# Tensor-product matmuls of the edge loop rewritten as split high/low float32r products, with new staging buffers and semaphores

A Trainium2 kernel in raw Bass, reviewed for correctness before it was run.

## The reference

~~~python
import numpy as np
import jax
import jax.numpy as jnp
def _softmax(x, axis=-1):
    return jax.nn.softmax(x, axis=axis)
def _gelu(x):
    return jax.nn.gelu(x, approximate=True)
def _silu(x):
    return jax.nn.silu(x)
def _sigmoid(x):
    return jax.nn.sigmoid(x)
def _layernorm(x, axis=-1, eps=1e-05):
    m = jnp.mean(x, axis=axis, keepdims=True)
    v = jnp.var(x, axis=axis, keepdims=True)
    return (x - m) / jnp.sqrt(v + eps)
def _scatter_add(tgt, idx, src, axis=0):
    return tgt.at[idx].add(src)
def _segment_sum(src, seg, n):
    return jax.ops.segment_sum(src, seg, n)
kernel_name = 'mk_gnn_resnorm_d2_gnn_r8_bca2d2'
def setup_inputs(seed: int=0):
    np.random.seed(seed)
    _w = jnp.asarray
    def _rec_inputs():
        import jax
        import jax.numpy as jnp
        _gk = jax.random.key(seed)
        x = 8.953e-05 + 1 * jax.random.normal(jax.random.fold_in(_gk, 1), (12500, 64), jnp.float32)
        src = jax.random.randint(jax.random.fold_in(_gk, 2), (200000,), 0, 12500, jnp.int32)
        dst = jax.random.randint(jax.random.fold_in(_gk, 3), (200000,), 0, 12500, jnp.int32)
        _o = jnp.argsort(dst, stable=True)
        src = src[_o]
        dst = dst[_o]
        edge_attr_64 = 1.36993e-05 + 0.999972 * jax.random.normal(jax.random.fold_in(_gk, 11), (200000, 64), jnp.float32)
        edge_attr_9 = 0.000739051 + 0.999958 * jax.random.normal(jax.random.fold_in(_gk, 12), (200000, 9), jnp.float32)
        return (x, src, dst, edge_attr_64, edge_attr_9)
    x, src, dst, edge_attr_64, edge_attr_9 = _rec_inputs()
    def _L0_gnn_setup():
        import jax, jax.numpy as jnp
        import numpy as np
        N, E = (1250, 40000)
        D, S, HE = (64, 9, 64)
        H, DQK, DV = (8, 16, 16)
        OK, OV = (H * DQK, H * DV)
        EPS_BN = 1e-05
        def tensor_product(x_e, sh, w, C):
            acc = sh[:, 0:1] * (x_e @ C[:, 0, :])
            for s in range(1, S):
                acc = acc + sh[:, s:s + 1] * (x_e @ C[:, s, :])
            return acc * w
        def mlp2(x, w1, b1, w2, b2):
            return jax.nn.relu(x @ w1 + b1) @ w2 + b2
        key = jax.random.key(seed)
        ks = jax.random.split(key, 20)
        g = lambda k, shape, fan: jax.random.normal(k, shape, jnp.float32) / np.float32(np.sqrt(fan))
        return {'tfn_features': jax.random.normal(ks[0], (N, D), jnp.float32), 'edge_features': jax.random.normal(ks[1], (E, HE), jnp.float32), 'edge_sh': jax.random.normal(ks[2], (E, S), jnp.float32), 'Wq': g(ks[3], (D, OK), D), 'Cqk': g(ks[4], (D, S, OK), D * S), 'Cv': g(ks[5], (D, S, OV), D * S), 'k_w1': g(ks[6], (HE, HE), HE), 'k_b1': jnp.zeros((HE,), jnp.float32), 'k_w2': g(ks[7], (HE, OK), HE), 'k_b2': jnp.zeros((OK,), jnp.float32), 'v_w1': g(ks[8], (HE, HE), HE), 'v_b1': jnp.zeros((HE,), jnp.float32), 'v_w2': g(ks[9], (HE, OV), HE), 'v_b2': jnp.zeros((OV,), jnp.float32), 'W_out': g(ks[10], (OV, D), OV), 'W_self': g(ks[11], (D, D), D), 'gamma': jnp.ones((D,), jnp.float32), 'beta': jnp.zeros((D,), jnp.float32), 'edge_index': jax.random.randint(ks[12], (2, E), 0, N, dtype=jnp.int32)}
    _L0_gnn_all = _L0_gnn_setup()
    _L0_gnn_in = {k: v for k, v in _L0_gnn_all.items() if k in ('Wq', 'Cqk', 'Cv', 'k_w1', 'k_b1', 'k_w2', 'k_b2', 'v_w1', 'v_b1', 'v_w2', 'v_b2', 'W_out', 'W_self', 'gamma', 'beta')}
    del _L0_gnn_all
    def _L1_gnn_setup():
        import jax, jax.numpy as jnp
        import numpy as np
        N_NODES = 6250
        N_EDGES = 100000
        H_DIM = 64
        def scatter_mean(e, receiver, num_segments):
            sums = jax.ops.segment_sum(e, receiver, num_segments=num_segments)
            counts = jax.ops.segment_sum(jnp.ones((e.shape[0],), e.dtype), receiver, num_segments=num_segments)
            return sums / jnp.maximum(counts, 1.0)[:, None]
        key = jax.random.key(seed)
        ks = jax.random.split(key, 10)
        h = H_DIM
        v = jax.random.normal(ks[0], (N_NODES, h), dtype=jnp.float32)
        e = jax.random.normal(ks[1], (N_EDGES, h), dtype=jnp.float32)
        edge_index = jax.random.randint(ks[2], (2, N_EDGES), 0, N_NODES, dtype=jnp.int64)
        def glorot(k, shape):
            fan_in, fan_out = shape
            lim = np.sqrt(6.0 / (fan_in + fan_out)).astype(np.float32)
            return jax.random.uniform(k, shape, jnp.float32, -lim, lim)
        W0 = glorot(ks[3], (2 * h, h))
        b0 = jnp.zeros((h,), jnp.float32)
        W1 = glorot(ks[4], (h, h))
        b1 = jnp.zeros((h,), jnp.float32)
        W2 = glorot(ks[5], (h, h))
        b2 = jnp.zeros((h,), jnp.float32)
        return {'v': v, 'edge_index': edge_index, 'e': e, 'W0': W0, 'b0': b0, 'W1': W1, 'b1': b1, 'W2': W2, 'b2': b2}
    _L1_gnn_all = _L1_gnn_setup()
    _L1_gnn_in = {k: v for k, v in _L1_gnn_all.items() if k in ('W0', 'b0', 'W1', 'b1', 'W2', 'b2')}
    del _L1_gnn_all
    return {'x': x, 'src': src, 'dst': dst, 'edge_attr_64': edge_attr_64, 'edge_attr_9': edge_attr_9, 'L0_gnn_Wq': _L0_gnn_in['Wq'], 'L0_gnn_Cqk': _L0_gnn_in['Cqk'], 'L0_gnn_Cv': _L0_gnn_in['Cv'], 'L0_gnn_k_w1': _L0_gnn_in['k_w1'], 'L0_gnn_k_b1': _L0_gnn_in['k_b1'], 'L0_gnn_k_w2': _L0_gnn_in['k_w2'], 'L0_gnn_k_b2': _L0_gnn_in['k_b2'], 'L0_gnn_v_w1': _L0_gnn_in['v_w1'], 'L0_gnn_v_b1': _L0_gnn_in['v_b1'], 'L0_gnn_v_w2': _L0_gnn_in['v_w2'], 'L0_gnn_v_b2': _L0_gnn_in['v_b2'], 'L0_gnn_W_out': _L0_gnn_in['W_out'], 'L0_gnn_W_self': _L0_gnn_in['W_self'], 'L0_gnn_gamma': _L0_gnn_in['gamma'], 'L0_gnn_beta': _L0_gnn_in['beta'], 'L1_gnn_W0': _L1_gnn_in['W0'], 'L1_gnn_b0': _L1_gnn_in['b0'], 'L1_gnn_W1': _L1_gnn_in['W1'], 'L1_gnn_b1': _L1_gnn_in['b1'], 'L1_gnn_W2': _L1_gnn_in['W2'], 'L1_gnn_b2': _L1_gnn_in['b2']}
def reference(x, src, dst, edge_attr_64, edge_attr_9, L0_gnn_Wq, L0_gnn_Cqk, L0_gnn_Cv, L0_gnn_k_w1, L0_gnn_k_b1, L0_gnn_k_w2, L0_gnn_k_b2, L0_gnn_v_w1, L0_gnn_v_b1, L0_gnn_v_w2, L0_gnn_v_b2, L0_gnn_W_out, L0_gnn_W_self, L0_gnn_gamma, L0_gnn_beta, L1_gnn_W0, L1_gnn_b0, L1_gnn_W1, L1_gnn_b1, L1_gnn_W2, L1_gnn_b2):
    import jax
    import jax.numpy as jnp
    def _L0_gnn_ref(tfn_features, edge_features, edge_sh, Wq, Cqk, Cv, k_w1, k_b1, k_w2, k_b2, v_w1, v_b1, v_w2, v_b2, W_out, W_self, gamma, beta, edge_index):
        import jax, jax.numpy as jnp
        import numpy as np
        N, E = (1250, 40000)
        D, S, HE = (64, 9, 64)
        H, DQK, DV = (8, 16, 16)
        OK, OV = (H * DQK, H * DV)
        EPS_BN = 1e-05
        def tensor_product(x_e, sh, w, C):
            acc = sh[:, 0:1] * (x_e @ C[:, 0, :])
            for s in range(1, S):
                acc = acc + sh[:, s:s + 1] * (x_e @ C[:, s, :])
            return acc * w
        def mlp2(x, w1, b1, w2, b2):
            return jax.nn.relu(x @ w1 + b1) @ w2 + b2
        edge_dst, edge_src = (edge_index[0], edge_index[1])
        n = tfn_features.shape[0]
        q = (tfn_features @ Wq).reshape(n, H, DQK)
        x_dst = tfn_features[edge_dst]
        wk = mlp2(edge_features, k_w1, k_b1, k_w2, k_b2)
        wv = mlp2(edge_features, v_w1, v_b1, v_w2, v_b2)
        k = tensor_product(x_dst, edge_sh, wk, Cqk).reshape(-1, H, DQK)
        v = tensor_product(x_dst, edge_sh, wv, Cv).reshape(-1, H, DV)
        attn = jnp.einsum('ehd,ehd->eh', q[edge_src], k)
        amax = jax.ops.segment_max(attn, edge_src, num_segments=n)
        ex = jnp.exp(attn - amax[edge_src])
        denom = jax.ops.segment_sum(ex, edge_src, num_segments=n)
        alpha = ex / (denom[edge_src] + 1e-16)
        upd = jax.ops.segment_sum(v * alpha[..., None], edge_src, num_segments=n)
        upd = upd.reshape(n, OV) @ W_out
        out = tfn_features @ W_self + upd
        mu = out.mean(axis=0)
        var = out.var(axis=0)
        return (out - mu) * jax.lax.rsqrt(var + EPS_BN) * gamma + beta
    def _L1_gnn_ref(v, edge_index, e, W0, b0, W1, b1, W2, b2):
        import jax, jax.numpy as jnp
        import numpy as np
        N_NODES = 6250
        N_EDGES = 100000
        H_DIM = 64
        def scatter_mean(e, receiver, num_segments):
            sums = jax.ops.segment_sum(e, receiver, num_segments=num_segments)
            counts = jax.ops.segment_sum(jnp.ones((e.shape[0],), e.dtype), receiver, num_segments=num_segments)
            return sums / jnp.maximum(counts, 1.0)[:, None]
        receiver = edge_index[1]
        agg = scatter_mean(e, receiver, v.shape[0])
        x = jnp.concatenate([agg, v], axis=-1)
        x = jax.nn.relu(x @ W0 + b0)
        x = jax.nn.relu(x @ W1 + b1)
        x = x @ W2 + b2
        return x
    edge_index = jnp.stack([src, dst])
    x = _layernorm(x + _L0_gnn_ref(x, edge_attr_64, edge_attr_9, L0_gnn_Wq, L0_gnn_Cqk, L0_gnn_Cv, L0_gnn_k_w1, L0_gnn_k_b1, L0_gnn_k_w2, L0_gnn_k_b2, L0_gnn_v_w1, L0_gnn_v_b1, L0_gnn_v_w2, L0_gnn_v_b2, L0_gnn_W_out, L0_gnn_W_self, L0_gnn_gamma, L0_gnn_beta, edge_index), axis=-1)
    x = _layernorm(x + _L1_gnn_ref(x, edge_index, edge_attr_64, L1_gnn_W0, L1_gnn_b0, L1_gnn_W1, L1_gnn_b1, L1_gnn_W2, L1_gnn_b2), axis=-1)
    return x
_drawn_inputs = setup_inputs
def setup_inputs(seed=0):
    import zlib
    import numpy as np
    out = dict(_drawn_inputs(seed))
    spreads = {'L0_gnn_k_b1': (0.0, 0.1),
     'L0_gnn_k_b2': (0.0, 0.1),
     'L0_gnn_v_b1': (0.0, 0.1),
     'L0_gnn_v_b2': (0.0, 0.1),
     'L0_gnn_gamma': (1.0, 0.2),
     'L0_gnn_beta': (0.0, 0.1),
     'L1_gnn_b0': (0.0, 0.1),
     'L1_gnn_b1': (0.0, 0.1),
     'L1_gnn_b2': (0.0, 0.1)}
    factors = {}
    for name, (base, spread) in spreads.items():
        noise = np.random.default_rng([zlib.crc32(name.encode()), seed]).standard_normal(out[name].shape)
        drawn = base * np.exp(spread * noise) if base else spread * noise
        out[name] = jnp.asarray(drawn.astype(out[name].dtype))
    for name, factor in factors.items():
        out[name] = (out[name] * factor).astype(out[name].dtype)
    return out
~~~

## The kernel before

This version passed the check below.

Parts that the change does not touch are left out, as marked.

~~~python
from contextlib import ExitStack
import concourse.bass as bass
from concourse import mybir
fp32 = mybir.dt.float32
bf16 = mybir.dt.bfloat16
i32 = mybir.dt.int32
ALU = mybir.AluOpType
ACT = mybir.ActivationFunctionType
AX = mybir.AxisListType
P = 128
N, E, D, S, H, DH = 12500, 200000, 64, 9, 8, 16
O = H * DH
CH = 512
TC = CH // P
UN = 4
NC = -(-E // (CH * UN)) * UN
EP = NC * CH
EC = EP // P
NT = 100
NP = NT * P
NB = NT // TC
G = 5
ROWS_OK = N // NT
SR = 448
ST = (S + 1) // 2
RW = O + D + H
BIG = 1e30
EPS = 1e-5
assert SR * SR == EP and ROWS_OK * NT == N and NT % TC == 0
class Chunk:
# ... lines 31 to 34 left out
    def value(self):
        return self.i * UN + self.r
    def slot(self, n):
        return self.r % n
    def turn(self, n):
# ... lines 40 to 46 left out
def gnn_kernel(nc, xg, xT, idx, dnow, dbefore, shT, eT, Wq, Ctp, W1, b1, Wk2, Wv2, b2, Wout, Wself, gamma, beta,
               M0, mb0, M1, mb1, M2, mb2, bsel, hsel, ident, mean64, out):
    dram = lambda name, shape, dt: nc.dram_tensor(name, shape, dt, kind="Internal").ap()
    qtab = dram("qtab", (NP, O), fp32)
    newd = dram("newd", (EP,), bf16)
    shp = dram("shp", (3, S * EP), bf16)
    rows = dram("rows", (EP, RW), fp32)
    ctx = ExitStack()
    with ctx:
        def sb(name, shape, dt=fp32):
            return ctx.enter_context(nc.sbuf_tensor(name, shape, dt))
        def pb(name, shape, dt=fp32):
            return ctx.enter_context(nc.psum_tensor(name, shape, dt))
        def sem(name):
            return ctx.enter_context(nc.semaphore(name))
        wq = sb("wq", [D, O])
        ctp = sb("ctp", [P, ST, 2 * O])
        w1 = sb("w1", [D, P])
        b1c = sb("b1c", [P, 1])
        w2 = sb("w2", [P, 2, O])
        b2c = sb("b2c", [P, 2])
        wout = sb("wout", [O, P])
        wself = sb("wself", [D, P])
        gb = sb("gb", [D, 2])
        m0a = sb("m0a", [D, P])
        m0b = sb("m0b", [D, P])
        m1 = sb("m1", [D, P])
        m2 = sb("m2", [D, P])
        mb = sb("mb", [D, 3])
        bs = sb("bs", [3 * S, ST, P], bf16)
        hs = sb("hs", [P, P])
        idn = sb("idn", [P, P])
        mn = sb("mn", [D, P])
        epsc = sb("epsc", [P, 1])
        endn = sb("endn", [P, NT + 1])
        lasti = sb("lasti", [P, NT], i32)
        some = sb("some", [P, NT])
        inv = sb("inv", [P, NT])
        banks = [pb(f"bank{i}", [P, 512]) for i in range(8)]
        load = sem("load")
        pool_passed, sp_passed = sem("pool_passed"), sem("sp_passed")
        with ExitStack() as prep:
            ps = lambda name, shape, dt=fp32: prep.enter_context(nc.sbuf_tensor(name, shape, dt))
            xq = ps("xq", [D, G, CH])
            dcur = ps("dcur", [P, EC], i32)
            dprv = ps("dprv", [P, EC], i32)
            same = ps("same", [P, EC])
            neg = ps("neg", [P, EC], bf16)
            lastd = ps("lastd", [P, SR], i32)
            nodei = ps("nodei", [P, NT + 1], i32)
            nodef = ps("nodef", [P, NT + 1])
            rowf = ps("rowf", [P, NT + 1])
            rowi = ps("rowi", [P, NT + 1], i32)
            rslot = ps("rslot", [P, 2], i32)
            grow = ps("grow", [P, 2, SR], i32)
            cmpo = ps("cmpo", [P, SR])
            cmpo2 = ps("cmpo2", [P, 2, SR])
            inrow = ps("inrow", [P, NT + 1])
            tmpc = ps("tmpc", [P, NT + 1])
            shin = ps("shin", [P, 2, EC])
            shr = ps("shr", [P, EC])
            shm = ps("shm", [P, EC])
# ... lines 109 to 123 left out
            with nc.Block() as block:
                @block.sync
                def _(sp):
# ... lines 127 to 132 left out
                    for dst, src in ((ctp[:, :, :], Ctp), (w1[:, :], W1), (b1c[:, :], b1), (b2c[:, :], b2),
# ... lines 134 to 136 left out
                                     (bs[:, :, :], bsel), (hs[:, :], hsel), (idn[:, :], ident), (mn[:, :], mean64)):
                        sp.dma_start(dst, src).then_inc(load, 16)
                    sp.wait_ge(dve_done, 1)
                    sp.dma_start(w2[0:D, 0, :], Wk2).then_inc(load, 16)
                    sp.dma_start(w2[D:P, 1, :], Wv2).then_inc(load, 16)
                    sp.wait_ge(negd, 2)
                    sp.dma_start(newd.rearrange("(p c) -> p c", p=P), neg[:, :]).then_inc(negs, 16)
# ... lines 144 to 162 left out
                    turns_of(sp, NB // G, turn)
                    sp.wait_ge(load, 16 * 21)
                    sp.wait_ge(negs, 16)
                    sp.wait_ge(shs[0], 16 * 5)
# ... lines 167 to 170 left out
                def _(pe):
                    pe.wait_ge(loads2, 16 * 4)
                    def turn(i):
                        for j in range(G):
# ... lines 175 to 177 left out
                            for k in range(TC):
                                mm = nc.tensor.matmul(banks[j][:, k * O:(k + 1) * O], xq[:, j, k * P:(k + 1) * P],
                                                      wq[:, :], start=True, stop=True)
                            mm.then_inc(qd, 1)
                    turns_of(pe, NB // G, turn)
                @block.scalar
                def _(act):
                    def turn(i):
                        for j in range(G):
# ... lines 187 to 189 left out
                            nc.scalar.activation(qs[:, j, :, :], banks[j][:, :].rearrange("p (t o) -> p t o", t=TC),
                                                 ACT.Copy).then_inc(qe, 1)
                    turns_of(act, NB // G, turn)
                @block.gpsimd
# ... lines 194 to 214 left out
                @block.vector
                def _(dve):
                    v = nc.vector
                    step = sem("prep_step")
                    n = [0]
                    def done(ins):
                        ins.then_inc(step, 1)
                        n[0] += 1
                        dve.wait_ge(step, n[0])
                    v.memset(w2[:, :, :], 0.0).then_inc(dve_done, 1)
                    v.memset(epsc[:, :], EPS).then_inc(dve_done, 1)
                    dve.wait_ge(loads2, 16 * 4)
                    dve.wait_ge(nodes_made, 1)
                    done(v.tensor_copy(nodef[:, :], nodei[:, :]))
                    def turn(j):
                        if past(j):
                            dve.wait_ge(level1, j)
                        v.tensor_scalar(cmpo[:, :], lastd[:, :], nodef[:, bass.ds(j, 1)], 0.0, ALU.is_le, ALU.add,
                                        accum_out=rowf[:, bass.ds(j, 1)]).then_inc(level1, 1)
                    turns_of(dve, NT + 1, turn)
                    dve.wait_ge(level1, NT + 1)
                    v.tensor_copy(rowi[:, :], rowf[:, :]).then_inc(rows_counted, 1)
                    v.tensor_tensor(same[:, :], dcur[:, :], dprv[:, :], ALU.is_equal).then_inc(negd, 1)
                    dve.wait_ge(negd, 1)
                    v.tensor_scalar(neg[:, :], same[:, :], 1.0, BIG, ALU.subtract, ALU.mult).then_inc(negd, 1)
                    for s in range(S):
                        dve.wait_ge(shl[s % 2], 16 * (s // 2 + 1))
# ... lines 242 to 246 left out
                        dve.wait_ge(shd, c + 1)
                        v.tensor_tensor(shr[:, :], shin[:, k, :], shb[:, k, 0, :], ALU.subtract).then_inc(shd, 1)
                        dve.wait_ge(shd, c + 2)
                        v.tensor_copy(shb[:, k, 1, :], shr[:, :]).then_inc(shd, 1)
                        dve.wait_ge(shd, c + 3)
                        v.tensor_tensor(shb[:, k, 2, :], shr[:, :], shb[:, k, 1, :], ALU.subtract).then_inc(shd, 1)
                        dve.wait_ge(shd, c + 4)
                    def count_row(j, turn, s):
# ... lines 255 to 272 left out
                    done(v.tensor_scalar(some[:, :], inv[:, :], 1.0, None, ALU.min))
                    done(v.tensor_scalar(tmpc[:, 0:NT], inv[:, :], 1.0, None, ALU.max))
                    done(v.reciprocal(inv[:, :], tmpc[:, 0:NT]))
                    done(v.tensor_tensor(inv[:, :], inv[:, :], some[:, :], ALU.mult))
        with ExitStack() as main:
            ms = lambda name, shape, dt=fp32: main.enter_context(nc.sbuf_tensor(name, shape, dt))
            idx_all = ms("idx_all", [P, 2 * EC], i32)
            idxs = ms("idxs", [P, 2, 2 * TC], i32)
            gx = ms("gx", [P, 2, TC, 2 * D])
            gq = ms("gq", [P, 2, TC, O])
            v2 = ms("v2", [D + H, UN, CH])
            hp = ms("hp", [3 * S, UN, CH], bf16)
            nm = ms("nm", [P, UN, CH], bf16)
            xd = ms("xd", [P, 2, CH])
            hid = ms("hid", [P, 2, CH])
            wk = ms("wk", [P, 2, CH])
            wv = ms("wv", [P, 2, CH])
            z = ms("z", [P, 2, ST, CH])
            wkq = ms("wkq", [P, 2, CH])
            kq = ms("kq", [P, 2, CH])
            vv = ms("vv", [P, 2, CH])
            mx = ms("mx", [P, 2, CH + 1])
            mprev = ms("mprev", [P, 2, CH])
            argd = ms("argd", [P, 2, CH])
            argp = ms("argp", [P, 2, CH])
            prob = ms("prob", [P, 2, CH])
            dec = ms("dec", [P, 2, CH])
            d2 = ms("d2", [D + H, 2, CH])
            pv = ms("pv", [P, 2, CH])
            n1 = ms("n1", [P, 2, CH])
            n2 = ms("n2", [D + H, 2, CH])
            ot = ms("ot", [P, 2, TC, RW])
            pair = banks[0:2]
            sbank = banks[2:4]
            tpk, tpv, qbank, abank = banks[4:8]
            e_in = [sem(f"edges_in{i}") for i in range(UN)]
            h_in = [sem(f"harmonics_in{i}") for i in range(UN)]
            n_in = [sem(f"newd_in{i}") for i in range(UN)]
            x_in = [sem(f"x_gathered{i}") for i in range(2)]
            q_in = [sem(f"q_gathered{i}") for i in range(2)]
            o_out = [sem(f"rows_stored{i}") for i in range(2)]
            idx_in, idx_made = sem("idx_in"), sem("idx_made")
            pair_full, pair_free = sem("pair_full"), sem("pair_copied")
            shb_full, z_done = sem("shb_full"), sem("z_done")
            tpk_full, tpv_full, q_full, a_full = sem("tpk_full"), sem("tpv_full"), sem("q_full"), sem("attn_full")
            wkq_done, kq_done, v_done = sem("wkq_done"), sem("kq_done"), sem("v_done")
            m_done, mcol_done, argp_done = sem("max_done"), sem("maxcol_done"), sem("argp_done")
            mprev_done, argd_done = sem("mprev_done"), sem("argd_done")
            prob_done, prob2_done, dec_done, mask_done, dec2_done = (
                sem("prob_done"), sem("prob2_done"), sem("dec_done"), sem("mask_done"), sem("dec2_done"))
            pv_done, n1_done, n2_done = sem("pv_done"), sem("n1_done"), sem("n2_done")
            zeroed = sem("zeroed")
            X_, HID, WK, WV, ROWA, ROWB = range(6)
            def use(t, k):
                if isinstance(t.i, int):
                    n = t.value()
                    if n <= 0:
                        return 4 * (n + 1) + k
                    if n >= NC - 1:
                        return 6 * (NC - 1) + 2 + 2 * (n - NC + 1) + k - 4
# ... lines 333 to 347 left out
            with nc.Block() as block:
                @block.sync
                def _(sp):
                    sp.dma_start(idx_all[:, :], idx).then_inc(idx_in, 16)
                    sp.wait_ge(zeroed, 3)
                    def loads(c):
# ... lines 354 to 357 left out
                        if not first:
                            sp.wait_ge(n2_done, old.value() + 1)
                            sp.sem_inc(sp_passed, 1)
                            sp.wait_ge(shb_full, (old.value() + 1) * ST)
                            sp.sem_inc(sp_passed, 1)
                            sp.wait_ge(mprev_done, old.value() + 1)
                            sp.sem_inc(sp_passed, 1)
                            sp.wait_ge(mask_done, old.value() + 1)
                            sp.sem_inc(sp_passed, 1)
                        sp.dma_start(v2[0:D, s, :], eT[:, bass.ds(at, CH)]).then_inc(e_in[s], 16)
                        part = shp.rearrange("j (s e) -> (j s) e", s=S)
                        sp.dma_start(hp[:, s, :], part[:, bass.ds(at, CH)]).then_inc(h_in[s], 16)
                        sp.dma_start(nm[:, s, :], newd[bass.ds(at, CH)].partition_broadcast(P)).then_inc(n_in[s], 16)
                    def store(c):
# ... lines 372 to 387 left out
                def _(pool):
# ... lines 389 to 409 left out
                    def softmax_args(c):
                        s = c.slot(2)
                        n = c.value() + 1
                        pool.wait_ge(m_done, n)
                        pool.wait_ge(n_in[c.slot(UN)], 16 * (c.turn(UN) + 1))
                        if not (isinstance(c.i, int) and c.value() < 2):
                            pool.wait_ge(dec_done, n - 2)
# ... lines 417 to 419 left out
                        nc.gpsimd.tensor_tensor(argd[:, s, :], mprev[:, s, :], mx[:, s, 1:CH + 1],
                                                ALU.subtract).then_inc(argd_done, 1)
                    pool.wait_ge(idx_in, 16)
                    gathers(Chunk(0, 0))
# ... lines 424 to 430 left out
                def _(act):
                    def take(t, k):
                        n = use(t, k)
                        act.wait_ge(pair_full, n + 1)
                        return pair[k % 2]
                    def old(c, by):
                        return not (isinstance(c.i, int) and c.value() < by)
                    def step(t, front, mid, rear):
                        c = t + 1
                        if front:
                            s = c.slot(2)
                            bank = take(t, X_)
                            if old(c, 2):
                                act.wait_ge(z_done, (c.value() - 1) * ST)
                            nc.scalar.activation(xd[:, s, :], bank[:, :], ACT.Copy).then_inc(pair_free, 1)
                            bank = take(t, HID)
                            nc.scalar.activation(hid[:, s, :], bank[:, :], ACT.Relu, bias=b1c[:, 0:1]).then_inc(pair_free, 1)
                        if rear:
# ... lines 449 to 453 left out
                            nc.scalar.activation(prob[:, s, :], argp[:, s, :], ACT.Exp).then_inc(prob_done, 1)
                            nc.scalar.activation(v2[D:D + H, b.slot(UN), :], argp[D:D + H, s, :], ACT.Exp)\
                                .then_inc(prob2_done, 1)
                            act.wait_ge(n_in[b.slot(UN)], 16 * (b.turn(UN) + 1))
                            if old(b, 2):
                                act.wait_ge(n2_done, n - 2)
                            nc.scalar.activation(d2[0:D, s, :], nm[0:D, b.slot(UN), :], ACT.Relu, bias=1.0)\
                                .then_inc(mask_done, 1)
                            act.wait_ge(argd_done, n)
                            if old(b, 2):
                                act.wait_ge(n1_done, n - 2)
                            nc.scalar.activation(dec[:, s, :], argd[:, s, :], ACT.Exp).then_inc(dec_done, 1)
                            nc.scalar.activation(d2[D:D + H, s, :], argd[D:D + H, s, :], ACT.Exp).then_inc(dec2_done, 1)
                        if front:
                            s = c.slot(2)
                            bank = take(t, WK)
                            if old(c, 2):
                                act.wait_ge(wkq_done, c.value() - 1)
                            nc.scalar.activation(wk[:, s, :], bank[:, :], ACT.Identity, bias=b2c[:, 0:1]).then_inc(pair_free, 1)
                            bank = take(t, WV)
                            if old(c, 2):
                                act.wait_ge(v_done, c.value() - 1)
                            nc.scalar.activation(wv[:, s, :], bank[:, :], ACT.Identity, bias=b2c[:, 1:2]).then_inc(pair_free, 1)
                        if rear:
                            b = t + (-1)
                            s = b.slot(2)
                            if old(b, 2):
                                act.wait_ge(o_out[s], 16 * b.turn(2))
                            for half, k in enumerate((ROWA, ROWB)):
                                bank = take(t, k)
                                nc.scalar.activation(ot[:, s, 2 * half:2 * half + 2, :],
                                                     bank[:, :].rearrange("p (t w) -> p t w", t=2)[:, :, 0:RW],
                                                     ACT.Copy).then_inc(pair_free, 1)
                    steps(act, step)
                @block.vector
                def _(dve):
# ... lines 490 to 493 left out
                    dve.wait_ge(zeroed, 3)
                    def old(c, by):
                        return not (isinstance(c.i, int) and c.value() < by)
                    def step(t, front, mid, rear):
                        if mid:
                            s, n = t.slot(2), t.value() + 1
                            dve.wait_ge(wkq_done, n)
                            dve.wait_ge(tpk_full, n)
                            v.tensor_tensor(kq[:, s, :], tpk[:, :], wkq[:, s, :], ALU.mult).then_inc(kq_done, 1)
                        if front:
                            c = t + 1
                            s = c.slot(2)
                            dve.wait_ge(pair_free, front_use(c, X_) + 1)
                            for j in range(ST):
                                r = D if j == ST - 1 else P
                                dve.wait_ge(shb_full, c.value() * ST + j + 1)
                                if j == 0 and old(c, 2):
                                    dve.wait_ge(tpv_full, c.value() - 1)
                                v.tensor_tensor(z[0:r, s, j, :], sbank[(s + j) % 2][0:r, :], xd[0:r, s, :],
                                                ALU.mult).then_inc(z_done, 1)
                        if rear:
                            b = t + (-1)
                            s, n = b.slot(2), b.value() + 1
                            dve.wait_ge(prob_done, n)
                            dve.wait_ge(v_done, n)
                            v.tensor_tensor(pv[:, s, :], vv[:, s, :], prob[:, s, :], ALU.mult).then_inc(pv_done, 1)
                            dve.wait_ge(pv_done, n)
                            dve.wait_ge(dec_done, n)
                            if old(b, 1):
                                dve.wait_ge(n2_done, n - 1)
                            if old(b, 2):
                                dve.wait_ge(pair_full, use(t + (-2), ROWB) + 1)
                            v.tensor_tensor_scan(n1[:, s, :], dec[:, s, :], pv[:, s, :], n1[:, 1 - s, CH - 1:CH],
                                                 ALU.mult, ALU.add).then_inc(n1_done, 1)
                            dve.wait_ge(prob2_done, n)
                            dve.wait_ge(mask_done, n)
                            dve.wait_ge(dec2_done, n)
                            v.tensor_tensor_scan(n2[:, s, :], d2[:, s, :], v2[:, b.slot(UN), :],
                                                 n2[:, 1 - s, CH - 1:CH], ALU.mult, ALU.add).then_inc(n2_done, 1)
                        if front:
                            c = t + 1
                            s, n = c.slot(2), c.value() + 1
                            dve.wait_ge(q_full, n)
                            dve.wait_ge(pair_free, front_use(c, WK) + 1)
                            if old(c, 2):
                                dve.wait_ge(kq_done, n - 2)
                            v.tensor_tensor(wkq[:, s, :], qbank[:, :], wk[:, s, :], ALU.mult).then_inc(wkq_done, 1)
                        if mid:
                            s, n = t.slot(2), t.value() + 1
                            dve.wait_ge(tpv_full, n)
                            dve.wait_ge(pair_free, front_use(t, WV) + 1)
                            v.tensor_tensor(vv[:, s, :], tpv[:, :], wv[:, s, :], ALU.mult).then_inc(v_done, 1)
                            dve.wait_ge(a_full, n)
                            dve.wait_ge(n_in[t.slot(UN)], 16 * (t.turn(UN) + 1))
                            if old(t, 1):
                                dve.wait_ge(mcol_done, n - 1)
                                dve.wait_ge(argd_done, n - 1)
                            v.tensor_tensor_scan(mx[:, s, 1:CH + 1], nm[:, t.slot(UN), :], abank[:, :], mx[:, s, 0:1],
                                                 ALU.add, ALU.max).then_inc(m_done, 1)
                            dve.wait_ge(m_done, n)
                            if old(t, 2):
                                dve.wait_ge(prob2_done, n - 2)
                            v.tensor_tensor(argp[:, s, :], abank[:, :], mx[:, s, 1:CH + 1], ALU.subtract).then_inc(argp_done, 1)
                            v.tensor_copy(mx[:, 1 - s, 0:1], mx[:, s, CH:CH + 1]).then_inc(mcol_done, 1)
                    steps(dve, step)
                @block.tensor
                def _(pe):
                    def take(t, k):
                        n = use(t, k)
                        if not (isinstance(t.i, int) and n < 2):
                            pe.wait_ge(pair_free, n - 1)
                        return pair[k % 2]
                    def old(c, by):
                        return not (isinstance(c.i, int) and c.value() < by)
                    def step(t, front, mid, rear):
                        c = t + 1
                        cs = c.slot(2)
                        def spread(j):
                            n = c.value() * ST + j
                            if not (isinstance(c.i, int) and n < 2):
                                pe.wait_ge(z_done, n - 1)
                            r = D if j == ST - 1 else P
                            nc.tensor.matmul(sbank[(cs + j) % 2][0:r, :], bs[:, j, 0:r], hp[:, c.slot(UN), :],
                                             start=True, stop=True).then_inc(shb_full, 1)
                        if front:
                            bank = take(t, X_)
                            pe.wait_ge(x_in[cs], 16 * TC * (c.turn(2) + 1))
                            for k in range(TC):
                                mm = nc.tensor.transpose(bank[:, k * P:(k + 1) * P], gx[:, cs, k, :], idn[:, :])
                            mm.then_inc(pair_full, 1)
                            bank = take(t, HID)
                            pe.wait_ge(e_in[c.slot(UN)], 16 * (c.turn(UN) + 1))
                            nc.tensor.matmul(bank[:, :], w1[:, :], v2[0:D, c.slot(UN), :],
                                             start=True, stop=True).then_inc(pair_full, 1)
                        if mid:
                            s, n = t.slot(2), t.value() + 1
                            pe.wait_ge(z_done, n * ST)
                            if old(t, 1):
                                pe.wait_ge(kq_done, n - 1)
                            for j in range(ST):
                                r = D if j == ST - 1 else P
                                mm = nc.tensor.matmul(tpk[:, :], ctp[0:r, j, 0:O], z[0:r, s, j, :],
                                                      start=(j == 0), stop=(j == ST - 1))
                            mm.then_inc(tpk_full, 1)
                        if front:
                            pe.wait_ge(h_in[c.slot(UN)], 16 * (c.turn(UN) + 1))
                            spread(0)
                            spread(1)
                            bank = take(t, WK)
                            pe.wait_ge(pair_free, use(t, HID) + 1)
                            nc.tensor.matmul(bank[:, :], w2[:, 0, :], hid[:, cs, :], start=True, stop=True)\
                                .then_inc(pair_full, 1)
                        if mid:
                            if old(t, 1):
                                pe.wait_ge(v_done, n - 1)
                            for j in range(ST):
                                r = D if j == ST - 1 else P
                                mm = nc.tensor.matmul(tpv[:, :], ctp[0:r, j, O:2 * O], z[0:r, s, j, :],
                                                      start=(j == 0), stop=(j == ST - 1))
                                if front and 1 <= j <= 3:
                                    spread(j + 1)
                            mm.then_inc(tpv_full, 1)
                        elif front:
                            for j in range(2, ST):
                                spread(j)
                        if front:
                            bank = take(t, WV)
                            nc.tensor.matmul(bank[:, :], w2[:, 1, :], hid[:, cs, :], start=True, stop=True)\
                                .then_inc(pair_full, 1)
                            pe.wait_ge(q_in[cs], 16 * TC * (c.turn(2) + 1))
                            if old(c, 1):
                                pe.wait_ge(wkq_done, c.value())
                            for k in range(TC):
                                mm = nc.tensor.transpose(qbank[:, k * P:(k + 1) * P], gq[:, cs, k, :], idn[:, :])
                            mm.then_inc(q_full, 1)
                        if mid:
                            pe.wait_ge(kq_done, n)
# ... lines 631 to 634 left out
                        if rear:
# ... lines 636 to 638 left out
                            for half, k in enumerate((ROWA, ROWB)):
                                bank = take(t, k)
                                for m in range(2):
                                    e0 = (2 * half + m) * P
                                    nc.tensor.transpose(bank[:, 256 * m:256 * m + O], n1[:, s, e0:e0 + P], idn[:, :])
                                    mm = nc.tensor.transpose(bank[:, 256 * m + O:256 * m + RW], n2[:, s, e0:e0 + P],
                                                             idn[0:D + H, 0:D + H])
                                mm.then_inc(pair_full, 1)
                    steps(pe, step)
        with ExitStack() as fin:
            fs = lambda name, shape, dt=fp32: fin.enter_context(nc.sbuf_tensor(name, shape, dt))
# ... lines 650 to 663 left out
            SS = {k: sem(f"{k}_made") for k in ("r", "y", "mean", "dd", "sq", "var", "sd", "rs", "x1", "z0", "h0", "z1",
# ... lines 665 to 667 left out
            with ExitStack() as fin1:
                f1 = lambda name, shape, dt=fp32: fin1.enter_context(nc.sbuf_tensor(name, shape, dt))
# ... lines 670 to 674 left out
                with nc.Block() as block:
# ... lines 676 to 701 left out
                    def _(pe):
                        t = nc.tensor
                        def turn(i):
                            for j in range(G):
# ... lines 706 to 708 left out
                                for k in range(TC):
                                    mm = t.transpose(banks[j][:, k * P:(k + 1) * P], up[:, j, k, :], idn[:, :])
                                mm.then_inc(upT_made, 1)
                            for j in range(G):
                                pe.wait_ge(upT_copied, i * G + (j + 1))
                                pe.wait_ge(av_made, i * G + (j + 1))
                                for k in range(TC):
                                    mm = t.transpose(banks[j][:, k * P:(k + 1) * P], av[:, j, k, :], idn[:, :])
                                mm.then_inc(avT_made, 1)
                            for j in range(G):
                                pe.wait_ge(avT_copied, i * G + (j + 1))
                                pe.wait_ge(x_l[j], i * 16 + 16)
                                t.matmul(banks[j][:, :], wself[:, :], xs[:, j, :], start=True, stop=False)
                                t.matmul(banks[j][:, :], wout[:, :], upT[:, j, :], start=False, stop=True).then_inc(o0_made, 1)
                        turns_of(pe, NB // G, turn)
                    @block.scalar
                    def _(act):
                        f = nc.scalar.activation
                        def turn(i):
                            for j in range(G):
                                act.wait_ge(upT_made, i * G + (j + 1))
                                if past(i):
                                    act.wait_ge(o0_made, i * G)
                                f(upT[:, j, :], banks[j][:, :], ACT.Copy).then_inc(upT_copied, 1)
                            for j in range(G):
                                act.wait_ge(avT_made, i * G + (j + 1))
                                f(ag[:, at(i, j)], banks[j][0:D, :], ACT.Copy).then_inc(avT_copied, 1)
                            for j in range(G):
                                act.wait_ge(o0_made, i * G + (j + 1))
                                f(o0[:, at(i, j)], banks[j][0:D, :], ACT.Copy).then_inc(o0_copied, 1)
                        turns_of(act, NB // G, turn)
                    @block.vector
# ... lines 741 to 769 left out
            with ExitStack() as fin2:
                f2 = lambda name, shape, dt=fp32: fin2.enter_context(nc.sbuf_tensor(name, shape, dt))
# ... lines 772 to 774 left out
                with nc.Block() as block:
# ... lines 776 to 849 left out
                    def _(dve):
# ... lines 851 to 871 left out
                        W = lambda k, j: work[k][:, j, :]
# ... lines 873 to 891 left out
def kernel(**inputs):
# ... lines 893 to 897 left out
    hd = lambda w: np.ascontiguousarray(w.reshape(w.shape[:-1] + (H, DH)).swapaxes(-1, -2).reshape(w.shape))
    pad_e = lambda v, fill: np.concatenate([v, np.full(EP - E, fill, v.dtype)])
    tiles = lambda v: pad_e(v, 0).reshape(NC, TC, P).transpose(2, 0, 1)
    col = lambda v: v.reshape(-1, 1)
    wide = lambda w: np.concatenate([w, np.zeros((w.shape[0], P - w.shape[1]), w.dtype)], axis=1)
    x = g["x"]
    xT = np.zeros((D, NT, P), x.dtype)
    xT[:, :, :ROWS_OK] = x.reshape(ROWS_OK, NT, D).transpose(2, 1, 0)
    both = np.concatenate([hd(g["L0_gnn_Cqk"]), hd(g["L0_gnn_Cv"])], axis=-1)
    ctp = np.zeros((2, D, ST, 2 * O), both.dtype)
    for s in range(S):
        ctp[s % 2, :, s // 2] = both[:, s]
    shT = np.zeros((S, EP), np.float32)
    shT[:, :E] = g["edge_attr_9"].T
    eT = np.zeros((D, EP), np.float32)
    eT[:, :E] = g["edge_attr_64"].T
    bsel = np.zeros((3, S, ST, P), np.float32)
    for s in range(S):
        bsel[:, s, s // 2, (s % 2) * D:(s % 2 + 1) * D] = 1
    hsel = (np.arange(P)[:, None] % H == np.arange(P)[None, :] % H).astype(np.float32)
    arrays = {
        "xg": np.concatenate([x, x], axis=1), "xT": xT.reshape(D, NP),
        "idx": np.concatenate([tiles(g["src"]), tiles(g["dst"])], axis=2).reshape(P, NC * 2 * TC),
        "dnow": pad_e(g["dst"], NP), "dbefore": np.concatenate([np.full(1, -1, np.int32), pad_e(g["dst"], NP)[:-1]]),
        "shT": shT, "eT": eT, "Wq": hd(g["L0_gnn_Wq"]), "Ctp": ctp.reshape(P, ST, 2 * O),
        "W1": np.concatenate([g["L0_gnn_k_w1"], g["L0_gnn_v_w1"]], axis=1),
        "b1": col(np.concatenate([g["L0_gnn_k_b1"], g["L0_gnn_v_b1"]])),
        "Wk2": hd(g["L0_gnn_k_w2"]), "Wv2": hd(g["L0_gnn_v_w2"]),
        "b2": np.stack([hd(g["L0_gnn_k_b2"]), hd(g["L0_gnn_v_b2"])], axis=1),
        "Wout": wide(g["L0_gnn_W_out"].reshape(H, DH, D).transpose(1, 0, 2).reshape(O, D)), "Wself": wide(g["L0_gnn_W_self"]),
        "gamma": col(g["L0_gnn_gamma"]), "beta": col(g["L0_gnn_beta"]),
        "M0": wide(g["L1_gnn_W0"]), "mb0": col(g["L1_gnn_b0"]), "M1": wide(g["L1_gnn_W1"]), "mb1": col(g["L1_gnn_b1"]),
        "M2": wide(g["L1_gnn_W2"]), "mb2": col(g["L1_gnn_b2"]),
        "bsel": bsel.reshape(3 * S, ST, P).astype(ml_dtypes.bfloat16), "hsel": hsel,
        "ident": np.eye(P, dtype=np.float32), "mean64": wide(np.full((D, D), 1.0 / D, np.float32)),
    }
    arrays = {f"in_{k}": np.ascontiguousarray(v) for k, v in arrays.items()}
    nc = bacc.Bacc("TRN2", target_bir_lowering=False, num_devices=1)
    args = [nc.dram_tensor(k, v.shape, mybir.dt.from_np(v.dtype), kind="ExternalInput").ap() for k, v in arrays.items()]
    res = nc.dram_tensor("out_y", (D, NP), fp32, kind="ExternalOutput").ap()
# ... lines 938 to 942 left out
~~~

## The change

The two large contractions per chunk (`tpk` and `tpv`) move from fp32 matmuls to float32r matmuls while keeping nearly fp32 accuracy. Weights are split once in the preparation block into `chi` and `clo`. Each chunk's `z` is split by the scalar engine into `zhi` and by the vector engine into `zlo`, and three products (hi·hi, hi·lo, lo·hi) are accumulated in PSUM. The odd ninth harmonic occupies only half the partitions, so its weights and its `z` are duplicated into the upper half. The low part of `z` is stored there, and one full-height matmul then gives two of its products.

~~~diff
--- before.py
+++ after.py
@@ -1,8 +1,9 @@
 from contextlib import ExitStack
 import concourse.bass as bass
 from concourse import mybir
 fp32 = mybir.dt.float32
+f32r = mybir.dt.float32r
 bf16 = mybir.dt.bfloat16
 i32 = mybir.dt.int32
 ALU = mybir.AluOpType
 ACT = mybir.ActivationFunctionType
@@ -59,9 +60,10 @@
             return ctx.enter_context(nc.psum_tensor(name, shape, dt))
         def sem(name):
             return ctx.enter_context(nc.semaphore(name))
         wq = sb("wq", [D, O])
-        ctp = sb("ctp", [P, ST, 2 * O])
+        chi = sb("chi", [P, ST, 2 * O], f32r)
+        clo = sb("clo", [P, ST, 2 * O], f32r)
         w1 = sb("w1", [D, P])
         b1c = sb("b1c", [P, 1])
         w2 = sb("w2", [P, 2, O])
         b2c = sb("b2c", [P, 2])
@@ -86,8 +88,9 @@
         load = sem("load")
         pool_passed, sp_passed = sem("pool_passed"), sem("sp_passed")
         with ExitStack() as prep:
             ps = lambda name, shape, dt=fp32: prep.enter_context(nc.sbuf_tensor(name, shape, dt))
+            ctp = ps("ctp", [P, ST, 2 * O])
             xq = ps("xq", [D, G, CH])
             dcur = ps("dcur", [P, EC], i32)
             dprv = ps("dprv", [P, EC], i32)
             same = ps("same", [P, EC])
@@ -223,8 +226,11 @@
                         dve.wait_ge(step, n[0])
                     v.memset(w2[:, :, :], 0.0).then_inc(dve_done, 1)
                     v.memset(epsc[:, :], EPS).then_inc(dve_done, 1)
                     dve.wait_ge(loads2, 16 * 4)
+                    dve.wait_ge(load, 16 * 21)
+                    done(v.tensor_copy(chi[:, :, :], ctp[:, :, :]))
+                    done(v.tensor_tensor(clo[:, :, :], ctp[:, :, :], chi[:, :, :].bitcast(fp32), ALU.subtract))
                     dve.wait_ge(nodes_made, 1)
                     done(v.tensor_copy(nodef[:, :], nodei[:, :]))
                     def turn(j):
                         if past(j):
@@ -286,9 +292,11 @@
             xd = ms("xd", [P, 2, CH])
             hid = ms("hid", [P, 2, CH])
             wk = ms("wk", [P, 2, CH])
             wv = ms("wv", [P, 2, CH])
-            z = ms("z", [P, 2, ST, CH])
+            z = ms("z", [P, ST, CH])
+            zhi = ms("zhi", [P, 2, ST, CH], f32r)
+            zlo = ms("zlo", [P, 2, ST - 1, CH], f32r)
             wkq = ms("wkq", [P, 2, CH])
             kq = ms("kq", [P, 2, CH])
             vv = ms("vv", [P, 2, CH])
             mx = ms("mx", [P, 2, CH + 1])
@@ -312,9 +320,9 @@
             q_in = [sem(f"q_gathered{i}") for i in range(2)]
             o_out = [sem(f"rows_stored{i}") for i in range(2)]
             idx_in, idx_made = sem("idx_in"), sem("idx_made")
             pair_full, pair_free = sem("pair_full"), sem("pair_copied")
-            shb_full, z_done = sem("shb_full"), sem("z_done")
+            shb_full, z_done, zhi_done, zlo_done = sem("shb_full"), sem("z_done"), sem("zhi_done"), sem("zlo_done")
             tpk_full, tpv_full, q_full, a_full = sem("tpk_full"), sem("tpv_full"), sem("q_full"), sem("attn_full")
             wkq_done, kq_done, v_done = sem("wkq_done"), sem("kq_done"), sem("v_done")
             m_done, mcol_done, argp_done = sem("max_done"), sem("maxcol_done"), sem("argp_done")
             mprev_done, argd_done = sem("mprev_done"), sem("argd_done")
@@ -465,8 +473,13 @@
                             nc.scalar.activation(dec[:, s, :], argd[:, s, :], ACT.Exp).then_inc(dec_done, 1)
                             nc.scalar.activation(d2[D:D + H, s, :], argd[D:D + H, s, :], ACT.Exp).then_inc(dec2_done, 1)
                         if front:
                             s = c.slot(2)
+                            if old(c, 2):
+                                act.wait_ge(tpv_full, c.value() - 1)
+                            for a, b in ((0, 3), (3, ST)):
+                                act.wait_ge(z_done, c.value() * ST + b)
+                                nc.scalar.activation(zhi[:, s, a:b, :], z[:, a:b, :], ACT.Copy).then_inc(zhi_done, 1)
                             bank = take(t, WK)
                             if old(c, 2):
                                 act.wait_ge(wkq_done, c.value() - 1)
                             nc.scalar.activation(wk[:, s, :], bank[:, :], ACT.Identity, bias=b2c[:, 0:1]).then_inc(pair_free, 1)
@@ -504,13 +517,12 @@
                             c = t + 1
                             s = c.slot(2)
                             dve.wait_ge(pair_free, front_use(c, X_) + 1)
                             for j in range(ST):
-                                r = D if j == ST - 1 else P
                                 dve.wait_ge(shb_full, c.value() * ST + j + 1)
-                                if j == 0 and old(c, 2):
-                                    dve.wait_ge(tpv_full, c.value() - 1)
-                                v.tensor_tensor(z[0:r, s, j, :], sbank[(s + j) % 2][0:r, :], xd[0:r, s, :],
+                                if j == 0 and old(c, 1):
+                                    dve.wait_ge(zlo_done, c.value() * 2)
+                                v.tensor_tensor(z[:, j, :], sbank[(s + j) % 2][:, :], xd[:, s, :],
                                                 ALU.mult).then_inc(z_done, 1)
                         if rear:
                             b = t + (-1)
                             s, n = b.slot(2), b.value() + 1
@@ -532,8 +544,15 @@
                                                  n2[:, 1 - s, CH - 1:CH], ALU.mult, ALU.add).then_inc(n2_done, 1)
                         if front:
                             c = t + 1
                             s, n = c.slot(2), c.value() + 1
+                            dve.wait_ge(zhi_done, 2 * n)
+                            if old(c, 2):
+                                dve.wait_ge(tpv_full, n - 2)
+                            v.tensor_tensor(zlo[:, s, :, :], z[:, 0:ST - 1, :], zhi[:, s, 0:ST - 1, :].bitcast(fp32),
+                                            ALU.subtract).then_inc(zlo_done, 1)
+                            v.tensor_tensor(zhi[D:P, s, ST - 1, :], z[D:P, ST - 1, :],
+                                            zhi[D:P, s, ST - 1, :].bitcast(fp32), ALU.subtract).then_inc(zlo_done, 1)
                             dve.wait_ge(q_full, n)
                             dve.wait_ge(pair_free, front_use(c, WK) + 1)
                             if old(c, 2):
                                 dve.wait_ge(kq_done, n - 2)
@@ -571,11 +590,17 @@
                         def spread(j):
                             n = c.value() * ST + j
                             if not (isinstance(c.i, int) and n < 2):
                                 pe.wait_ge(z_done, n - 1)
-                            r = D if j == ST - 1 else P
-                            nc.tensor.matmul(sbank[(cs + j) % 2][0:r, :], bs[:, j, 0:r], hp[:, c.slot(UN), :],
+                            nc.tensor.matmul(sbank[(cs + j) % 2][:, :], bs[:, j, :], hp[:, c.slot(UN), :],
                                              start=True, stop=True).then_inc(shb_full, 1)
+                        def product(out, o, s, j):
+                            hi, lo = chi[:, j, o:o + O], clo[:, j, o:o + O]
+                            nc.tensor.matmul(out[:, :], hi, zhi[:, s, j, :], start=(j == 0), stop=False)
+                            if j < ST - 1:
+                                nc.tensor.matmul(out[:, :], hi, zlo[:, s, j, :], start=False, stop=False)
+                                return nc.tensor.matmul(out[:, :], lo, zhi[:, s, j, :], start=False, stop=False)
+                            return nc.tensor.matmul(out[:, :], lo[0:D, :], zhi[0:D, s, j, :], start=False, stop=True)
                         if front:
                             bank = take(t, X_)
                             pe.wait_ge(x_in[cs], 16 * TC * (c.turn(2) + 1))
                             for k in range(TC):
@@ -586,15 +611,13 @@
                             nc.tensor.matmul(bank[:, :], w1[:, :], v2[0:D, c.slot(UN), :],
                                              start=True, stop=True).then_inc(pair_full, 1)
                         if mid:
                             s, n = t.slot(2), t.value() + 1
-                            pe.wait_ge(z_done, n * ST)
+                            pe.wait_ge(zlo_done, n * 2)
                             if old(t, 1):
                                 pe.wait_ge(kq_done, n - 1)
                             for j in range(ST):
-                                r = D if j == ST - 1 else P
-                                mm = nc.tensor.matmul(tpk[:, :], ctp[0:r, j, 0:O], z[0:r, s, j, :],
-                                                      start=(j == 0), stop=(j == ST - 1))
+                                mm = product(tpk, 0, s, j)
                             mm.then_inc(tpk_full, 1)
                         if front:
                             pe.wait_ge(h_in[c.slot(UN)], 16 * (c.turn(UN) + 1))
                             spread(0)
@@ -606,11 +629,9 @@
                         if mid:
                             if old(t, 1):
                                 pe.wait_ge(v_done, n - 1)
                             for j in range(ST):
-                                r = D if j == ST - 1 else P
-                                mm = nc.tensor.matmul(tpv[:, :], ctp[0:r, j, O:2 * O], z[0:r, s, j, :],
-                                                      start=(j == 0), stop=(j == ST - 1))
+                                mm = product(tpv, O, s, j)
                                 if front and 1 <= j <= 3:
                                     spread(j + 1)
                             mm.then_inc(tpv_full, 1)
                         elif front:
@@ -906,15 +927,17 @@
     both = np.concatenate([hd(g["L0_gnn_Cqk"]), hd(g["L0_gnn_Cv"])], axis=-1)
     ctp = np.zeros((2, D, ST, 2 * O), both.dtype)
     for s in range(S):
         ctp[s % 2, :, s // 2] = both[:, s]
+    ctp[1, :, ST - 1] = both[:, S - 1]
     shT = np.zeros((S, EP), np.float32)
     shT[:, :E] = g["edge_attr_9"].T
     eT = np.zeros((D, EP), np.float32)
     eT[:, :E] = g["edge_attr_64"].T
     bsel = np.zeros((3, S, ST, P), np.float32)
     for s in range(S):
         bsel[:, s, s // 2, (s % 2) * D:(s % 2 + 1) * D] = 1
+    bsel[:, S - 1, ST - 1, :] = 1
     hsel = (np.arange(P)[:, None] % H == np.arange(P)[None, :] % H).astype(np.float32)
     arrays = {
         "xg": np.concatenate([x, x], axis=1), "xT": xT.reshape(D, NP),
         "idx": np.concatenate([tiles(g["src"]), tiles(g["dst"])], axis=2).reshape(P, NC * 2 * TC),
~~~

## The check

The check is the build for the chip, then a run in the instruction-level simulator with its race detector on. The run must end, and the outputs must be finite and agree with the reference within bounds. The ways it can end:

A. it passes
B. a data race: two accesses to the same memory (SBUF, PSUM or DRAM) that nothing orders, a PSUM bank conflict among them
C. a semaphore race: a wait that different increments can meet, or an increment or clear that is not ordered with a wait and can change what the wait sees
D. deadlock or hang: instructions wait on each other for ever, whether the build finds the cycle, the simulator stops, or the run times out
E. NaN or inf turns up in an output or on the way
F. wrong values: finite, but they differ from the reference by more than the check allows
G. a read of memory that was never written or still holds another tile's data, or an access out of bounds
H. the build refuses the kernel: no space, an operand or instruction that the hardware rules do not allow, or a check of the builder such as low-precision accumulation
I. the chip stops the program with an error

## The review, before the run

**`z`, now one buffer.** The vector engine writes it; the scalar engine (`zhi`) and the vector engine (`zlo`) read it. Chunk c's first write waits on `dve.wait_ge(zlo_done, c.value() * 2)`. With two increments per chunk, that means both subtractions of chunk c-1 are done. Those came after `dve.wait_ge(zhi_done, 2 * n)`, so the scalar reads are done too. The vector engine's read of its own `z` is ordered through `z_done`, then the scalar copy, then `zhi_done`. Safe.

**`zhi`, two slots, two writers.** The scalar engine overwrites a slot after `act.wait_ge(tpv_full, c.value() - 1)`, which is the last `tpv` matmul of chunk c-2. The `tpk` reads precede it on the PE. The in-place write of `zhi[D:P, s, ST - 1, :]` follows both scalar copies (`2 * n`) and touches the same elements it reads. PE waits `zlo_done, n * 2`, which covers both writers transitively. Safe.

**`zlo`.** Its guard is `tpv_full, n - 2` with n = c+1, again chunk c-2. Safe.

**`z_done`.** The scalar waits are `c*5+3` and `c*5+5`, matching slices 0:3 and 3:5. The old waits in `spread` and before `xd` still count five per chunk.

**Deadlock, step t (c = t+1).**
- PE runs `tpk(t)`, spreads 0 and 1, WK, `tpv(t)` with spreads 2 to 4, WV, q, then rows.
- The scalar engine now holds the WK copy until all five `z` of c exist. PE needs that copy only at ROWA, after spread 4.
- WK and WV matmuls need only the X and HID copies, which come before `zhi`.
- Vector runs `z` before its rear scans, and those need only scalar work issued before `zhi`.
- `zlo(c)` follows `zhi(c)`, and `tpk(c)` is one step later.
- The prologue (t = -1) takes the `elif front` spreads and closes the same way. No cycle found.

**Preparation.** `dve.wait_ge(load, 16 * 21)` comes after the `w2` memset that releases the last two loads. The 19 list entries, as reconstructed from the buffers, plus two `w2` loads make 21. All precede `sp.wait_ge(negd, 2)`, so the new wait cannot block its own supply. `clo` reads `chi` after `done`.

**Layout.** `xg` holds x twice, so `xd` is full on 128 rows. `bsel[:, S - 1, ST - 1, :] = 1` spreads harmonic 8 to all rows, and `ctp[1, :, ST - 1]` repeats its weights. At j = 4, `hi` times `zhi` gives Chi·zhi + Chi·zlo, and `lo[0:D]` times `zhi[0:D]` adds Clo·zhi. No term is missing or doubled. Every row that is read has been written, since `spread` and `z` now use all partitions.

**PSUM.** Only the first matmul has `start=True` and only the final one has `stop=True`. Interleaved spreads go to other banks. `sbank` alternation is unchanged because ST is odd.

**Names.** The loop variable `b` in the scalar step is shadowed, but the later rear block sets `b = t + (-1)` again.

**Numerics.** The Trainium skill's DMA page says a float32r destination always casts, which fits rounding on write. The residual is then the small remainder, and only lo·lo is dropped.

**Operands.** Both matmul inputs are float32r, and every writer of `chi`, `clo`, `zhi` and `zlo` outputs float32r. Moving width is 512. Vector inputs start in equal quadrants (0 or 64).

**Space.** The main phase needs about 160 KB per partition: `z` 10, `zhi` 20, `zlo` 16, `idx_all` 12.5, the rest as before. About 20 KB is persistent. The total of 180 KB is under the roughly 208 KB the skill's SBUF page gives as usable. The final phase gains 5 KB of persistent weights; its own tensors are not shown.

**Least trust.** The build is the weakest point: float32r rules for the K = 64 matmul `lo[0:D, :]`, and final-phase space.

A 0.77, B 0.04, C 0.02, D 0.03, E 0.01, F 0.04, G 0.01, H 0.07, I 0.01

Forecast: A.

## The result

The version passed the check.

## Which parts matter

Each of these was run through the same check:

- the change without its part at lines 590 to 596 (from `pe.wait_ge(z_done, n * ST)`) of the kernel before: was refused by the build ("IndexError: too many indices for AP: access pattern is 3-dimensional, but 4 were indexed /   line 578, in gnn_kernel: @block.tensor /   line 670, in _: steps(pe, step)")

## Why

The version passed, so build, race detector and comparison are clean in the simulator. The orderings below are read from the code; no run removed them one at a time.

**`z`, reduced from two slots to one.** Vector rewrites it for chunk c only after `dve.wait_ge(zlo_done, c.value() * 2)`. Each chunk makes two `zlo_done` increments, so the wait covers both subtractions of chunk c-1. Those came after `dve.wait_ge(zhi_done, 2 * n)`, which covers both scalar reads of `z`. Vector's wait on `tpk_full` before `kq` of chunk c-1 comes earlier in the same step and already gives this order, because PE waits for `zlo_done` at `n * 2` before that `tpk`; by the code the explicit wait repeats it (not run).

**`zhi`, two writers and several readers.** Scalar refills a slot after `act.wait_ge(tpv_full, c.value() - 1)`, the end of `tpv` for chunk c-2. The PE issues that chunk's `tpk` matmuls earlier. Vector's own reads of the slot for chunk c-2 finished before `zlo_done`, which the PE awaited before `tpk`. The in-place write of `zhi[D:P, s, ST - 1, :]` follows both scalar copies.

**PE input.** `pe.wait_ge(zlo_done, n * 2)` replaces `pe.wait_ge(z_done, n * ST)`. The old wait would say nothing about `zhi` or `zlo`, and no other wait shown puts the `tpk` matmuls after `zlo`, so they could start before the split was complete (not run). The run that left this part out does not test that: `ctp[0:r, j, 0:O], z[0:r, s, j, :]` came back, `z` has three dimensions, and the build stopped with "IndexError: too many indices for AP". It shows only that the old indexing and the new `z` cannot live together.

**Progress within a step.** In scalar's order, the X and HID copies precede the `zhi` copies, and the WK copy follows them. In PE order, WK needs only the HID copy, spreads 2 to 4 follow inside `tpv`, and ROWA, which needs the WK copy, comes later still. In vector's order, `kq` of chunk t, then `z` of chunk c, then the rear scans, then `zlo`. Scalar's `zhi` waits for `z`, which waits for spreads that do not need the WK copy. No cycle closes.

**Ninth harmonic.** `ctp[1, :, ST - 1] = both[:, S - 1]` copies its weights to the upper rows, and `bsel[:, S - 1, ST - 1, :] = 1` spreads the harmonic over all rows. Rows 0 to 63 give high by high, rows 64 to 127 give high by low, and `lo[0:D, :]` with `zhi[0:D, s, j, :]` gives low by high. Using the full height of `lo` would have added an extra low-by-low term, tiny and probably invisible to the check (not run). Omitting the `bsel` line would have left the upper half of that `z` slice zero, dropping its high-by-low correction (not run).

**Accumulation.** `start=(j == 0)` sits only on the first product and `stop=True` only on the `lo[0:D, :]` product. Spreads interleaved into `tpv` write `sbank`, different banks.

**Space.** Main-phase buffers come to about 157 KB and persistent ones to about 20 KB per partition. The preparation and final phases are partly left out, so their fit rests on the build passing.

What float32r rounds to is not stated anywhere above. The evidence also does not show how much accuracy each correction term supplies.

## On a chip

Nothing shown settles whether a chip rounds float32r writes and multiplies float32r operands as the simulator does, and the split depends on that. The Trainium skill's VectorE page warns that an instruction whose two SBUF inputs start in different quadrants can hang together with a later Vector instruction; by the code both inputs of each new subtraction start in the same one, at partition 0 or at 64.

## The review in hindsight

The review forecast A and was right. The deciding steps were pairing each reused buffer with a wait in real counts (two `zlo_done` and two `zhi_done` per chunk) and checking that moving the WK copy behind the `zhi` copies closes no cycle, since spreads 2 to 4 precede ROWA in PE order.

Two weak spots did not change the outcome. The sentence that a float32r destination "always casts" comes from a rule about DMA, and the review applied it to scalar and vector writes; that was an inference, and the run, which shows only outputs within the bounds, does not confirm it directly. The space count covered the main phase and mentioned the final one but not preparation, which grew as well: `ctp` moved there while `chi` and `clo` are already held, a net 10 KB more per partition.

## What to carry to other kernels

When a double-buffered tensor becomes a single buffer with derived copies, list every reader of the single buffer and check that the waits before its next write cover each of them, counting all increments per trip, here two for each chunk. When a copy engine gets a new early wait, write out each engine's order within a step and see whether anything it waits for needs work it now issues later. A buffer that loses a dimension must be changed at every use: leaving one use in the old form was refused by the build with an index error.
